# A change to a kernel

A Trainium2 kernel in raw Bass. Each change is traced through the code before it is run; then its result is given, and at the end why.

## The inputs

From the reference program:

~~~python
kernel_name = 'mk_gnn_preln_d1_gnn_r64_586c95'
~~~

The reference program's inputs, by name, type and shape:

~~~text
x: float32 [100000, 160]
src: int32 [25000]
dst: int32 [25000]
edge_attr_3: float32 [25000, 3]
edge_attr_64: float32 [25000, 64]
L0_gnn_W_skip0: float32 [64, 96]
L0_gnn_W_skip1: float32 [32, 32]
L0_gnn_W_nl0: float32 [64, 64]
L0_gnn_W_nl1: float32 [32, 32]
L0_gnn_W_fc1: float32 [64, 64]
L0_gnn_W_fc2: float32 [64, 224]
L0_gnn_W_out_s: float32 [96, 96]
L0_gnn_W_out_v: float32 [128, 32]
~~~

## The kernel

This version passes the check below. Parts that the changes do not touch are left out, as marked.

~~~python
from contextlib import ExitStack
import concourse.bass as bass
from concourse import mybir
ALU = mybir.AluOpType
ACT = mybir.ActivationFunctionType
F32 = mybir.dt.float32
F16 = mybir.dt.float16
BF16 = mybir.dt.bfloat16
I32 = mybir.dt.int32
AX_X = mybir.AxisListType.X
P = 128
EPS = 1e-5
def gnn_layer(nc, x, src, dst, edge_vec, edge_feat_t, w_skip0, w_skip1, w_nl0, w_nl1,
              w_fc1, w_fc2, w_out_s, w_out_v, out):
    N, F = x.shape
    S = w_skip0.shape[0]
    V = w_skip1.shape[0]
    SG = w_skip0.shape[1]
    W = w_fc2.shape[1]
    Z = SG + 3 * V
    assert (S, V, F, SG, W) == (64, 32, 160, 96, 224)
    ET, NT = src.shape
    GE = 4
    NG = NT // GE
    EF = w_fc1.shape[0]
    assert NT % GE == 0
    G = 8
    MN = P * G
    NM = -(-N // MN)
    LAST_P = (N - (NM - 1) * MN) // G
    assert N % G == 0
    BPM = G // 2
    NB = NM * BPM
    CAP = P // 2
    BR, BLOCK, BATCH = 20, 10, 5
# ... lines 36 to 38 left out
    LOCAL, NODE = Z, Z + 1
    TU = SG + 6 * V
    TS = 256
    messages = nc.dram_tensor("messages", (1 + ET * NT, MW), F32).ap()
    with ExitStack() as ctx:
        def sb(name, shape, dt=F32):
            return ctx.enter_context(nc.sbuf_tensor(name, shape, dt))
        def sem(name):
            return ctx.enter_context(nc.semaphore(name))
# ... lines 48 to 56 left out
        neg_half = sb("neg_half", [P, G])
# ... lines 58 to 90 left out
        wsk_a = sb("wsk_a", [P, SG + 2 * V])
        wsk_z = sb("wsk_z", [P, 4 * V])
        wnl_a = sb("wnl_a", [P, S + 2 * V])
# ... lines 94 to 96 left out
        wo_s = sb("wo_s", [S + V, SG])
        wo_v = sb("wo_v", [P, 2 * V])
        wo_u = sb("wo_u", [P, 2 * V])
# ... lines 100 to 102 left out
        both = sb("both", [ET, 2, BATCH])
# ... lines 104 to 109 left out
        msg = sb("msg", [ET, 2, GE, Z + V])
# ... lines 111 to 113 left out
        U, XU = 4, 8
        LV = 16
        SEED = 1597463007.0
        xb = sb("xb", [P, XU, G, F])
        n_stat = sb("n_stat", [P, 2, U * G, 6])
        n_sum = sb("n_sum", [P, 2, 5, U * G])
        n_seed = sb("n_seed", [P, 2, U * G], I32)
        n_step = sb("n_step", [P, 2, 2, U * G])
        n_rstd = sb("n_rstd", [P, 2, U * G])
        n_bias = sb("n_bias", [P, 2, U * G])
        nn = sb("nn", [P, 2, 2, F, 4])
        with ExitStack() as msg_ctx:
# ... lines 126 to 128 left out
            xg = sb_msg("xg", [P, D, GE, F])
# ... lines 130 to 134 left out
            hn = sb_msg("hn", [ET, 2, F, GE])
# ... lines 136 to 141 left out
            w4xv = sb_msg("w4xv", [ET, GE, 3, V])
            cr_a = sb_msg("cr_a", [ET, GE, 3, V])
            cr_b = sb_msg("cr_b", [ET, GE, 3, V])
            tpt = sb_msg("tpt", [P, 2, 3 * ET])
        RC = 10
        NC = NT // RC
        CREDIT = 2 * RC
        again = sb("again", [ET, 2, RC, MW])
        rel = sb("rel", [ET, 2, RC])
        macro_base = sb("macro_base", [ET, 1])
        iota_key = sb("iota_key", [ET, MN])
        key_hot = sb("key_hot", [ET, 2, MN])
        slot_m = sb("slot_m", [P, U, BPM], I32)
# ... lines 155 to 161 stand in the diff
        s_w = sem("s_w")
        s_clr = sem("s_clr")
        s_const = sem("s_const")
        s_gp_steps = sem("s_gp_steps")
        s_dve_steps = sem("s_dve_steps")
        s_tab = sem("s_tab")
        s_sqrt = sem("s_sqrt")
        s_wready = sem("s_wready")
        s_row0 = sem("s_row0")
        s_held = sem("s_held")
        b_hot = sem("b_hot")
        b_pre = sem("b_pre")
        b_rank = sem("b_rank")
# ... lines 175 to 208 left out
        e_w4xv = sem("e_w4xv")
        e_gp = sem("e_gp")
        e_tp = sem("e_tp")
        e_tt = sem("e_tt")
        e_ttsb = sem("e_ttsb")
        e_m = sem("e_m")
        e_msb = sem("e_msb")
        e_st = [sem("e_st0"), sem("e_st1")]
        class Nodes:
            def __init__(self, name):
                self.x = [sem(f"{name}_x{u}") for u in range(XU)]
                self.idx = sem(f"{name}_idx")
                self.g = [sem(f"{name}_g{u}") for u in range(U)]
# ... lines 222 to 232 stand in the diff
        FIRST, SECOND, OPEN, ROUNDS = "first", "second", "open", "rounds"
        main = Nodes("n")
        redo = Nodes("r")
        r_iota = sem("r_iota")
        r_key = sem("r_key")
        r_m = [sem("r_m0"), sem("r_m1")]
        r_rel = sem("r_rel")
        r_base = sem("r_base")
        r_used = sem("r_used")
        weight_loads = [(wfc2[0:EF, :], w_fc2), (wfc2[EF:2 * EF, :], w_fc2)]
        for j in range(2):
            part = slice(EF * j, EF * j + EF)
            weight_loads.append((wfc1[part, part], w_fc1))
        weight_loads += [(wo_s[:, :], w_out_s), (wo_u[S:2 * S, V:2 * V], w_out_v[0:S, :]),
                         (wo_u[0:2 * V, 0:V], w_out_v[S:S + 2 * V, :]),
                         (wsk_a[0:S, 0:SG], w_skip0), (wnl_a[0:S, 0:S], w_nl0)]
        for j in range(2):
            weight_loads.append((wo_v[2 * V * j:2 * V * j + 2 * V, V * j:V * j + V], w_out_v[S:S + 2 * V, :]))
            rows = slice(S + V * j, S + V * j + V)
            weight_loads += [(wsk_a[rows, SG + V * j:SG + V * j + V], w_skip1),
                             (wnl_a[rows, S + V * j:S + V * j + V], w_nl1)]
        for j in range(4):
            cols = slice(V * j, V * j + V)
            weight_loads += [(wsk_z[j:P:4, cols], w_skip1), (wnl_z[j:P:4, cols], w_nl1)]
        def wait(eng, s, value):
            if not (isinstance(value, int) and value <= 0):
                eng.wait_ge(s, value)
        def earlier(q, b, depth, per):
            return q // depth * per if isinstance(q, int) else (q - b) * (per // depth)
# ... lines 262 to 286 left out
        def macros(eng, body):
            full = (NM - 4 - XU) // XU
            for i in range(XU):
                body(i, i % XU)
            with eng.Fori(0, full) as r:
                for u in range(XU):
                    body(XU * r + (XU + u), u)
            for i in range(XU + XU * full, NM):
                body(i, i % XU)
        def macro_exists(i):
            return not isinstance(i, int) or 0 <= i < NM
        with ExitStack() as psum_ctx:
# ... lines 299 to 306 left out
            p_x = bank[2][0:ET, :].rearrange("p (t c) -> p t c", c=TS)[:, :, 0:F]
            p_m = bank[3][0:ET, 0:2 * (V + Z)].rearrange("p (t c) -> p t c", c=V + Z)
# ... lines 309 to 312 left out
            f_x = bank[3][0:ET, :].rearrange("p (t c) -> p t c", c=TS)[:, :, 0:F]
            q_t = [bank[h][:, 0:5 * P] for h in range(2)]
            q_z = [bank[2 + h][:, :].rearrange("p (t c) -> p t c", c=TS) for h in range(2)]
            block = psum_ctx.enter_context(nc.Block())
            @block.sync
            def _(sp):
# ... lines 319 to 330 left out
                def load_f(q, c):
                    wait(sp, e_h1, q - 1)
# ... lines 333 to 339 left out
                def nodes(n, every, parts=(FIRST, SECOND, OPEN, ROUNDS)):
                    def load_x(i, u):
                        rows = x[bass.ds(i * MN, MN), :].rearrange("(p g) f -> p g f", g=G)
                        sp.dma_start(xb[:, u, :, :], rows).then_inc(n.x[u], 16)
                    def load_last(u):
                        rows = x[(NM - 1) * MN:N, :].rearrange("(p g) f -> p g f", g=G)
                        sp.dma_start(xb[0:LAST_P, u, :, :], rows).then_inc(n.x[u], 16)
                    def store_o(i, u):
                        sp.wait_ge(n.res, i + 1)
                        if isinstance(i, int) and i == NM - 1:
                            rows = out[(NM - 1) * MN:N, :].rearrange("(p g) f -> p g f", g=G)
                            sp.dma_start(rows, ob[0:LAST_P, u % U, :, :]).then_inc(n.st[u % U], 16)
                        else:
                            rows = out[bass.ds(i * MN, MN), :].rearrange("(p g) f -> p g f", g=G)
                            sp.dma_start(rows, ob[:, u % U, :, :]).then_inc(n.st[u % U], 16)
                    if OPEN in parts:
                        for i in range(XU):
# ... lines 357 to 359 left out
                    def round_n(i, u):
                        if macro_exists(i - 1):
                            store_o(i - 1, (u + 7) % XU)
                        if isinstance(i, int) and i + 7 == NM - 1:
                            load_last((u + 7) % XU)
                        elif macro_exists(i + 7) and macro_exists(i - 1):
                            load_x(i + 7, (u + 7) % XU)
                        if every:
# ... lines 368 to 374 left out
                    store_o(NM - 1, (NM - 1) % XU)
                    for u in range(U):
                        sp.wait_ge(n.st[u], 16 * len(range(u, NM, U)))
# ... lines 378 to 384 left out
            def _(pool):
# ... lines 386 to 400 left out
                def gathers(q, b, tiles=range(GE)):
                    wait(pool, e_norm, q - D + 1)
# ... lines 403 to 413 left out
                def tile_b(t, k, q):
                    if k % BATCH == BATCH - 1:
# ... lines 416 to 419 left out
                        wait(pool, b_slot, (BR - BR // BATCH) * (q - 1) + k - k // BATCH)
# ... lines 421 to 423 left out
                        pool.tensor_tensor(evens[:, b, :], both[:, b, :], rounder[:], ALU.add).then_inc(b_split, 1)
                        pool.wait_ge(b_share, 2 * n + 1)
                        pool.tensor_tensor(share[:, b, :], share[:, b, :], first_slot[:, tiles], ALU.add).then_inc(b_share, 1)
# ... lines 427 to 432 left out
                        pool.tensor_tensor(slot[:, first:k + 1], evens[:, b, :], share[:, b, :], ALU.add).then_inc(b_dec, 1)
                        r = k % BLOCK
                        wait(pool, b_tab, t - BLOCK + 1)
# ... lines 436 to 447 left out
                def round_e(q, b):
# ... lines 449 to 452 left out
                    if within(q - 1):
# ... lines 454 to 456 left out
                        wait(pool, e_tp, p)
                        pool.tensor_tensor(cr_a[:, :, 0:2, :], w4xv[:, :, 1:3, :],
                                           h[:, :, 2:4].unsqueeze(3).to_broadcast((ET, GE, 2, V)), ALU.mult)
                        pool.tensor_tensor(cr_a[:, :, 2, :], w4xv[:, :, 0, :],
                                           h[:, :, 1:2].to_broadcast((ET, GE, V)), ALU.mult).then_inc(e_gp, 1)
                def nodes(n, every):
                    def fetch(i, u):
                        m = u % U
                        wait(pool, n.z, 2 * (i - U) + 2)
# ... lines 466 to 471 left out
                    if not every:
                        fetch(0, 0)
                        fetch(1, 1)
                    def round_n(i, u):
                        if macro_exists(i + 2) and not every:
                            fetch(i + 2, (u + 2) % XU)
# ... lines 478 to 485 left out
                with pool.If(pool.value_load(most_i[0:1, 0:1]) > CAP):
                    pool.iota(iota_i[:], pattern=[[1, 4], [G, P]], base=0, channel_multiplier=0).then_inc(r_iota, 1)
                    nodes(redo, True)
            @block.vector
            def _(dve):
# ... lines 491 to 495 left out
                for t in (wfc1, wo_v, wo_u, wsk_a, wsk_z, wnl_a, wnl_z, row0, zeros_w):
                    last = dve.memset(t[:], 0.0)
                link(last)
# ... lines 499 to 503 left out
                def rows_of(q, b):
                    wait(dve, e_x[b], earlier(q, b, D, 64))
# ... lines 506 to 515 left out
                link(dve.tensor_tensor(tmp_a[:], tmp_a[:], tmp_b[:], ALU.add))
                dve.tensor_tensor(bin_of[:], tmp_a[:], tmp_c[:], ALU.add)
                link(dve.tensor_scalar(tmp_b[:], src_i[:], 1, 1, ALU.logical_shift_right, ALU.bitwise_and))
                link(dve.tensor_copy(odd[:], tmp_b[:]))
                link(dve.tensor_scalar(weight[:], odd[:], W_ODD - W_EVEN, W_EVEN, ALU.mult, ALU.add))
                def layer_norm(rows, stat, sums, chain, base, done):
                    for t in range(rows.shape[1]):
                        last = dve.bn_stats(stat[:, t, :], rows[:, t, :])
                    last.then_inc(chain, 1)
                    dve.wait_ge(chain, base + 1)
                    dve.tensor_tensor(sums[:, 0, :], stat[:, :, 1], stat[:, :, 4], ALU.subtract)
                    dve.tensor_tensor(sums[:, 1, :], stat[:, :, 2], stat[:, :, 5], ALU.add)
                    dve.tensor_tensor(sums[:, 2, :], stat[:, :, 1], stat[:, :, 4], ALU.add).then_inc(chain, 1)
                    dve.wait_ge(chain, base + 2)
                    dve.tensor_tensor(sums[:, 3, :], sums[:, 0, :], sums[:, 0, :], ALU.mult)
                    dve.tensor_scalar(sums[:, 1, :], sums[:, 1, :], 1.0 / F, EPS, ALU.mult, ALU.add).then_inc(chain, 1)
                    dve.wait_ge(chain, base + 3)
                    dve.scalar_tensor_tensor(out=sums[:, 4, :], in0=sums[:, 3, :], scalar=0.25,
                                             in1=sums[:, 1, :], op0=ALU.mult, op1=ALU.add).then_inc(done, 1)
# ... lines 535 to 540 left out
                def stats_e(q, b):
                    dve.wait_ge(e_x[b], earlier(q, b, D, 64) + 64)
                    wait(dve, e_norm, q - D + 1)
# ... lines 544 to 546 left out
                def bins_of(t, k):
                    wait(dve, b_tab, t - BR + 1)
# ... lines 549 to 554 left out
                dve.tensor_scalar(unit[:], odd[:], 1.0 / W_ODD / W_EVEN - W_EVEN ** -2, W_EVEN ** -2, ALU.mult, ALU.add)
                dve.tensor_scalar(unit_odd[:], odd[:], SHARE / W_ODD / W_EVEN, None, ALU.mult)
                dve.tensor_scalar(sign[:], odd[:], -SHARE - 1.0, 1.0, ALU.mult, ALU.add)
# ... lines 558 to 561 left out
                link(dve.tensor_scalar(unit_of_slot[:], unit_of_slot[:], 1.0 / W_ODD - 1.0 / W_EVEN, 1.0 / W_EVEN,
                                       ALU.mult, ALU.add))
                link(dve.tensor_tensor(vec_sq[:], vec[:], vec[:], ALU.mult))
                link(dve.tensor_tensor(vec_d2[:], vec_sq[:, :, 0], vec_sq[:, :, 1], ALU.add))
                dve.tensor_tensor(vec_d2[:], vec_d2[:], vec_sq[:, :, 2], ALU.add).then_inc(s_tab, 1)
# ... lines 567 to 569 left out
                def tile_b(t, k, q):
                    if k % BLOCK == 3 and not (isinstance(t, int) and t < BR):
# ... lines 572 to 574 left out
                        dve.scalar_tensor_tensor(out=empty[:, r, :], in0=p_tab[r], scalar=0.0, in1=empty[:, r, :],
                                                 op0=ALU.is_equal, op1=ALU.add).then_inc(b_empty, 1)
                    wait(dve, b_rank, t - 1)
                    wait(dve, b_dec, BR // BATCH * q + k // BATCH + 1 - BR // BATCH)
                    dve.wait_ge(b_pre, t + 1)
                    dve.tensor_tensor_reduce(out=rank_junk[:, k % 2, :], in0=bin_hot[:, k, :], in1=p_cnt[k % 2], scale=1.0,
                                             scalar=0.0, op0=ALU.mult, op1=ALU.add,
# ... lines 582 to 586 left out
                    if isinstance(t, int) and t == BLOCK + BATCH:
                        stats_e(1, 1)
                    if isinstance(t, int) and t == BR - 1:
                        shift_e(0, 0)
                edge_tiles(dve, tile_b)
                dve.wait_ge(s_sqrt, 1)
                link(dve.reciprocal(vec_r[:], vec_r[:]))
                link(dve.tensor_tensor(vec_n[:, 0, :], vec_r[:], vec_d2[:], ALU.mult))
                link(dve.tensor_tensor(vec_n[:, 1, :], vec_n[:, 0, :], vec_r[:], ALU.mult))
                link(dve.tensor_scalar(vec_n[:, 0, :], vec_n[:, 1, :], -0.5, 1.5, ALU.mult, ALU.add))
                link(dve.tensor_tensor(vec_r[:], vec_r[:], vec_n[:, 0, :], ALU.mult))
                link(dve.tensor_tensor(hat[:, :, 0:3], vec[:], vec_r[:, :].unsqueeze(2).to_broadcast((ET, NT, 3)), ALU.mult))
                dve.tensor_copy(hat[:, :, 3], hat[:, :, 0]).then_inc(s_tab, 1)
# ... lines 600 to 612 stand in the diff
                dve.wait_ge(b_rows_sb, 1)
                for r in range(2):
                    dve.scalar_tensor_tensor(out=empty[:, r, :], in0=p_tab[r], scalar=0.0, in1=empty[:, r, :],
                                             op0=ALU.is_gt, op1=ALU.mult).then_inc(b_free, 1)
                def table():
                    dve.wait_ge(b_free, 3)
                    for r in range(2):
                        last = dve.scalar_tensor_tensor(out=tab_row[:, r, :], in0=empty[:, r, :], scalar=2.0 * BLOCK * ET,
                                                        in1=tab_row[:, r, :], op0=ALU.mult, op1=ALU.add)
                    last.then_inc(b_table, 1)
                    dve.wait_ge(b_table, 1)
                    dve.tensor_tensor(empty[:, 0, :], tab_row[:, 0, :], tab_row[:, 1, :], ALU.add).then_inc(b_table, 1)
                    dve.tensor_scalar(rest[:], whole[:], ROUND, None, ALU.add).then_inc(b_most, 1)
# ... lines 626 to 640 left out
                def products(p, c):
                    first = isinstance(p, int) and p == 0
                    rows = f_x if first else p_x
                    row_s, row_v = rows[:, :, 0:S], rows[:, :, S:F].rearrange("p t (i k) -> p t i k", i=3)
                    w = w_sb[:, c, :, :]
                    h3 = hat[:, bass.ds(p * GE, GE), 0:3].unsqueeze(3)
# ... lines 647 to 649 left out
                    wait(dve, e_gp, p)
                    wait(dve, e_tp, p)
                    wait(dve, e_tt, GE * (p - 1))
                    dve.tensor_tensor(w4xv[:], w[:, :, W - V:W].unsqueeze(2).to_broadcast((ET, GE, 3, V)),
                                      row_v, ALU.mult).then_inc(e_w4xv, 1)
                    dve.tensor_tensor(xvh[:], h3.to_broadcast((ET, GE, 3, V)), row_v, ALU.mult).then_inc(e_dot, 1)
                    parts = tp[:, c, :, SG:SG + 6 * V].rearrange("p t (i k) -> p t i k", i=3)
                    dve.tensor_tensor(tp[:, c, :, :].rearrange("p t (j k) -> p t j k", j=2)[:, :, :, 0:S],
                                      w[:, :, 0:2 * S].rearrange("p t (j k) -> p t j k", j=2),
                                      row_s.unsqueeze(2).to_broadcast((ET, GE, 2, S)), ALU.mult)
                    dve.tensor_tensor(parts[:, :, :, 0:V],
                                      w[:, :, 2 * S:2 * S + V].unsqueeze(2).to_broadcast((ET, GE, 3, V)),
                                      row_v, ALU.mult).then_inc(e_px, 1)
                    dve.wait_ge(e_dot, 3 * p + 1)
                    dve.tensor_tensor(dot[:, 0, :, :], xvh[:, :, 0, :], xvh[:, :, 1, :], ALU.add).then_inc(e_dot, 1)
                    dve.wait_ge(e_w4xv, p + 1)
                    dve.tensor_tensor(cr_b[:, :, 0, :], w4xv[:, :, 2, :], h[:, :, 1:2].to_broadcast((ET, GE, V)), ALU.mult)
                    dve.wait_ge(e_dot, 3 * p + 2)
                    dve.tensor_tensor(dot[:, 1, :, :], dot[:, 0, :, :], xvh[:, :, 2, :], ALU.add).then_inc(e_dot, 1)
                    dve.tensor_tensor(cr_b[:, :, 1:3, :], w4xv[:, :, 0:2, :],
                                      h[:, :, 2:4].unsqueeze(3).to_broadcast((ET, GE, 2, V)), ALU.mult).then_inc(e_cross, 1)
                    dve.wait_ge(e_dot, 3 * p + 3)
                    dve.tensor_tensor(tp[:, c, :, S:S + V], dot[:, 1, :, :],
                                      w[:, :, 2 * S + V:2 * S + 2 * V], ALU.mult)
# ... lines 674 to 677 left out
                def complete(p, c):
                    h3 = hat[:, bass.ds(p * GE, GE), 0:3].unsqueeze(3).to_broadcast((ET, GE, 3, V))
                    v = msg[:, c, :, SG:Z].rearrange("p t (i k) -> p t i k", i=3)
                    dve.wait_ge(e_msb, 2 * p + 2)
                    wait(dve, e_fix, p)
                    dve.tensor_tensor(hu[:], msg[:, c, :, Z:Z + V].unsqueeze(2).to_broadcast((ET, GE, 3, V)), h3,
                                      ALU.mult).then_inc(e_hu, 1)
                    dve.wait_ge(e_hu, p + 1)
                    dve.tensor_tensor(v, v, hu[:], ALU.add)
# ... lines 687 to 704 left out
                def nodes(n, every, parts=(FIRST, SECOND, OPEN, ROUNDS)):
                    def stats_n(i, u, first=0, last=G):
                        if first == 0:
                            dve.wait_ge(n.x[u], earlier(i, u, XU, 16) + 16)
                        for g in range(first, last):
                            done = dve.bn_stats(n_stat[:, u // U, u % U * G + g, :], xb[:, u, g, :])
                        if last == G and (u % U == U - 1 or isinstance(i, int) and i == NM - 1):
# ... lines 712 to 714 left out
                    def spread(i, u):
# ... lines 716 to 719 left out
                        dve.tensor_tensor(sums[:, 1, :], stat[:, :, 2], stat[:, :, 5], ALU.add)
                        dve.tensor_tensor(sums[:, 2, :], stat[:, :, 1], stat[:, :, 4], ALU.add).then_inc(n.root, 1)
                    def squares(i, u):
# ... lines 723 to 726 left out
                        dve.tensor_scalar(sums[:, 1, :], sums[:, 1, :], 1.0 / F, EPS, ALU.mult, ALU.add).then_inc(n.root, 1)
                    def variance(i, u):
# ... lines 729 to 731 left out
                        dve.scalar_tensor_tensor(out=sums[:, 4, :], in0=sums[:, 3, :], scalar=0.25, in1=sums[:, 1, :],
                                                 op0=ALU.mult, op1=ALU.add).then_inc(n.root, 1)
# ... lines 734 to 738 left out
                    def seed(i, u):
                        b, base = u // U, level(i, u)
                        wait(dve, n.norm, 2 * (i - U))
                        dve.wait_ge(n.root, base + 5)
                        dve.tensor_scalar(n_rstd[:, b, :].bitcast(I32), n_seed[:, b, :], -1.0, SEED, ALU.mult,
                                          ALU.add).then_inc(n.root, 2)
                    def root_a(i, u, k):
                        b, base = u // U, level(i, u) + 3 * k
                        y = n_rstd[:, b, :]
# ... lines 748 to 754 left out
                    def root_c(i, u, k):
                        b, base = u // U, level(i, u) + 3 * k
                        y = n_rstd[:, b, :]
                        dve.wait_ge(n.root, base + 9)
                        dve.scalar_tensor_tensor(out=y, in0=n_step[:, b, 1, :], scalar=1.5, in1=y,
                                                 op0=ALU.add, op1=ALU.mult).then_inc(n.root, 1)
                    def shift_n(i, u):
                        b, base = u // U, level(i, u)
                        dve.wait_ge(n.root, base + 16)
                        shift(n_bias[:, b, :], n_sum[:, b, :, :], n_rstd[:, b, :]).then_inc(n.ln, U)
                    def hot_n(i, u, half):
                        m = u % U
                        if half == 0:
                            dve.wait_ge(n.g[m], earlier(i, m, U, 64) + 64)
                            wait(dve, n.z, 2 * (i - 2) + 2)
                        bins = slice(2 * half, 2 * half + 2)
                        made = dve.tensor_tensor(hot[:, u % 2, bins, :], iota_local[:].unsqueeze(1).to_broadcast((P, 2, P)),
                                                 mg[:, m, bins, LOCAL:LOCAL + 1].to_broadcast((P, 2, P)), ALU.is_equal)
                        if half == 1:
                            made.then_inc(n.hot, 1)
                    def gate(i, u, h):
                        if h == 0:
                            wait(dve, n.st[u % U], earlier(i, u % U, U, 16))
# ... lines 778 to 788 stand in the diff
                        dve.tensor_tensor(o, o, xb[:, u, :, :], ALU.add).then_inc(n.res, 1)
                    def places(i):
                        def chunk(k, b):
                            c = i * NC + k
                            dve.wait_ge(r_m[b], (c + (2 if b == 0 else 1)) // 2 * 16 if isinstance(c, int)
                                        else (c + (2 if b == 0 else 1)) * 8)
                            dve.tensor_scalar(rel[:, b, :], again[:, b, :, NODE], macro_base[:, :], None,
                                              ALU.subtract).then_inc(r_rel, 1)
                            dve.wait_ge(r_rel, c + 1)
                            for t in range(RC):
                                m = c * RC + t
                                dve.wait_ge(r_used, m - 1 + CREDIT)
                                dve.tensor_scalar(key_hot[:, t % 2, :], iota_key[:], rel[:, b, t:t + 1], None,
                                                  ALU.is_equal).then_inc(n.hot, 1)
# ... lines 803 to 808 stand in the diff
                    if SECOND in parts:
                        stats_n(2, 2)
                        stats_n(3, 3)
                        spread(0, 0)
                        stats_n(4, 4, 0, 4)
                        squares(0, 0)
                        stats_n(4, 4, 4, 6)
                        variance(0, 0)
                        stats_n(4, 4, 6, 7)
                        halve(0, 0)
                        stats_n(4, 4, 7, 8)
                        seed(0, 0)
                        stats_n(5, 5, 0, 1)
                        for k in range(3):
                            root_a(0, 0, k)
                            stats_n(5, 5, 2 * k + 1, 2 * k + 2)
                            root_b(0, 0, k)
# ... lines 826 to 831 stand in the diff
                        stats_n(7, 7)
                    if ROUNDS not in parts:
                        return
                    if not every:
                        hot_n(0, 0, 0)
                        hot_n(0, 0, 1)
                    def round_n(i, u):
                        before, after = (u + 7) % XU, (u + 1) % XU
                        j, w = i + 2, (u + 2) % XU
                        extract = u % U == 2 and macro_exists(j)
                        s, v = i + 6, (u + 6) % XU
                        measure = macro_exists(s) and macro_exists(i - 2)
                        if macro_exists(i - 1):
# ... lines 845 to 850 stand in the diff
                            residual(i - 1, before)
                        if extract:
                            variance(j, w)
                        if macro_exists(i + 1) and not every:
                            hot_n(i + 1, after, 0)
                            if extract:
                                halve(j, w)
                            hot_n(i + 1, after, 1)
                        elif extract:
                            halve(j, w)
                        if extract:
                            seed(j, w)
                            if measure:
# ... lines 864 to 889 left out
                        if every:
# ... lines 891 to 895 left out
                    gate(NM - 1, (NM - 1) % XU, 1)
                    residual(NM - 1, (NM - 1) % XU)
# ... lines 898 to 900 left out
                with dve.If(dve.value_load(most_i[0:1, 0:1]) > CAP):
                    dve.wait_ge(r_iota, 1)
                    for g in range(2):
                        dve.tensor_scalar(iota_key[:, 512 * g:512 * g + 512], iota_i[0:ET, :], float(4 * g), None, ALU.add)
# ... lines 905 to 908 left out
            def _(act):
                act.wait_ge(s_tab, 1)
                act.activation(vec_r[:], vec_d2[:], ACT.Sqrt).then_inc(s_sqrt, 1)
                def norm_e(q, b, tiles):
                    act.wait_ge(e_ln, q + 1)
                    wait(act, e_t, q - 1)
                    for t in tiles:
                        last = act.activation(hn[:, b % 2, :, t], xg[0:ET, b, t, :], ACT.Relu,
                                              bias=e_bias[:, b, t:t + 1], scale=e_rstd[:, b, t:t + 1])
                    if GE - 1 in tiles:
                        last.then_inc(e_norm, 1)
                act.wait_ge(b_const, 1)
                def tile_b(t, k, q):
                    if k % BATCH < BATCH - 1:
                        done, s = (BR - BR // BATCH) * q + k - k // BATCH, (k - k // BATCH) % 2
                        act.wait_ge(b_dec, BR // BATCH * q + k // BATCH + 1)
                        act.activation(off_slot[:, s, :], iota_slot[0:ET, :], ACT.Abs, bias=slot[:, k:k + 1],
                                       scale=-1.0).then_inc(b_off, 1)
                        wait(act, b_tab, t - BLOCK + 1)
                        act.wait_ge(b_off, done + 1)
                        r = k % BLOCK
                        act.activation(slot_v[:, r, :], off_slot[:, s, :], ACT.Relu, bias=row_no[:, r:r + 1],
                                       scale=neg_row[:, r:r + 1]).then_inc(b_slot, 1)
# ... lines 932 to 944 left out
                for r in range(2):
                    last = act.activation(tab_row[:, r, :], p_tab[r], ACT.Copy, scale=unit_of_slot[:, 0:1])
                last.then_inc(b_rows_sb, 1)
                def round_e(q, b):
                    c = b % 2
                    first = isinstance(q, int) and q == 0
                    def take(t):
                        p = q - 2
                        if within(p):
                            act.wait_ge(e_tt, GE * p + t + 1)
                            wait(act, e_m, GE * p + t - 1)
                            act.activation(tpt[:, t % 2, :], p_tt, ACT.Copy).then_inc(e_ttsb, 1)
                    def put(p, c, j):
                        if within(p):
                            act.wait_ge(e_m, GE * p + 2 * j + 2)
                            if j == 0:
                                wait(act, e_st[c], earlier(p, c, 2, 16))
                            act.activation(msg[:, c, 2 * j:2 * j + 2, :], p_m, ACT.Copy).then_inc(e_msb, 1)
                    if within(q) and not first:
                        act.wait_ge(e_t, q + 1)
                        wait(act, e_xs, q - 1)
# ... lines 966 to 968 left out
                    if within(q) and not first:
                        act.wait_ge(e_h1, q + 1)
                        wait(act, e_w, q)
# ... lines 972 to 974 left out
                        norm_e(q + 1, (b + 1) % D, range(0, 2))
                    take(2)
                    put(q - 2, c, 0)
                    if within(q + 1):
                        norm_e(q + 1, (b + 1) % D, range(2, 4))
                    take(3)
                    if within(q) and not first:
                        act.wait_ge(e_w, q + 1)
                        wait(act, e_tp, q - 1)
                        act.activation(w_sb[:, c, :, :], p_w, ACT.Copy).then_inc(e_wsb, 1)
                    if isinstance(q, int) and q == NG + 2:
                        nodes(main, False, (OPEN,))
                def nodes(n, every, parts=(FIRST, SECOND, OPEN, ROUNDS)):
# ... lines 988 to 994 stand in the diff
                        last.then_inc(n.norm, 1)
                    def evacuate(i, h):
# ... lines 997 to 1006 stand in the diff
                        act.activation(slot_m[:, m, :], slots_i[:, bass.ds(i * BPM, BPM)], ACT.Copy).then_inc(n.idx, 1)
                    if OPEN in parts:
                        norm(0, 0, 0)
                        norm(0, 0, 1)
                        if not every:
                            act.wait_ge(b_fin, 1)
                            for i in range(U):
                                rows_of(i, i)
                    if ROUNDS not in parts:
                        return
# ... lines 1017 to 1034 stand in the diff
                with act.If(act.value_load(most_i[0:1, 0:1]) > CAP):
                    nodes(redo, True)
            @block.tensor
            def _(pe):
                pe.wait_ge(b_hot, 1)
                for o in (*p_cnt, *p_tab):
                    pe.matmul(o, zeros_h[0:ET, 0:o.shape[0]], zeros_h[0:ET, :], start=True, stop=False,
                              skip_group_check=True)
                def count(k, tri, of, stop=False):
                    return pe.matmul(p_cnt[k % 2], tri[:], bin_hot[:, of % BR, :], start=False, stop=stop,
                                     skip_group_check=True)
                def table(t, k, q):
                    if k % BLOCK == 0:
                        wait(pe, b_empty, 2 * q + k // BLOCK - 1)
# ... lines 1049 to 1053 left out
                    pe.matmul(p_tab[k // BLOCK % 2], slot_v[:, k % BLOCK, :], bin_hot[:, k, :], start=False, stop=closing,
                              skip_group_check=True).then_inc(b_tab, 1)
                idt = ident[0:ET, 0:ET]
                def turn_first():
# ... lines 1058 to 1060 left out
                    pe.transpose(f_t[:, GE, :], hn[:, 0, P:F, :], idt).then_inc(e_t, 1)
# ... lines 1062 to 1066 left out
                def weights_first():
                    pe.wait_ge(e_hid, 1)
                    for t in (0, 2, 1, 3):
                        part = slice(EF * (t // 2), EF * (t // 2) + EF)
                        last = pe.matmul(f_w[:, t, :], hid[part, t % 2 * ET:(t % 2 + 1) * ET], wfc2[part, :],
                                         start=True, stop=True)
                    last.then_inc(e_w, 1)
# ... lines 1074 to 1076 left out
                def rows(to, c):
                    for t in range(GE):
                        pe.matmul(to[:, t, 0:P], ht[:, c, t, :], wnl_a[:],
                                  start=(t % 2 == 0), stop=True, skip_group_check=True)
                        if t % 2 == 1:
                            j = t // 2
                            last = pe.matmul(to[:, 2 * j:2 * j + 2, P:F], ht[:, c, GE, :],
                                             wnl_z[:, 2 * V * j:2 * V * j + 2 * V],
                                             start=False, stop=True, skip_group_check=True)
                    return last
# ... lines 1087 to 1111 left out
                TURN = (0, SG, SG + P)
                def turn_rows(q, c):
                    pe.wait_ge(e_norm, q + 1)
                    wait(pe, e_ht, q)
                    wait(pe, e_hid, q)
                    for t in range(GE):
                        pe.transpose(p_t[:, t, :], hn[:, c, 0:P, t], idt)
                    pe.transpose(p_t[:, GE, :], hn[:, c, P:F, :], idt).then_inc(e_t, 1)
                def round_e(q, b):
                    p, c = q - 2, b % 2
                    first = isinstance(q, int) and q == 0
                    def turn(t, p=p, c=c):
# ... lines 1124 to 1127 left out
                        wait(pe, e_ttsb, GE * p + t)
                        for i in range(3):
                            last = pe.transpose(p_tt[:, i * ET:(i + 1) * ET], tp[:, c, t, TURN[i]:TURN[i] + P], idt)
                        last.then_inc(e_tt, 1)
                    def project(t):
# ... lines 1133 to 1137 left out
                        if t % 2 == 0:
                            wait(pe, e_msb, 2 * p + t // 2)
                        a = tpt[:, t % 2, :]
                        pe.matmul(p_m[:, t % 2, 0:SG], a[0:SG, 0:ET], wo_s[:], start=(t % 2 == 0), stop=True,
                                  skip_group_check=True)
                        pe.matmul(p_m[:, t % 2, SG:SG + 2 * V], a[:, ET:2 * ET], wo_v[:], start=False, stop=True,
                                  skip_group_check=True)
                        last = pe.matmul(p_m[:, t % 2, SG + 2 * V:Z + V], a[:, 2 * ET:3 * ET], wo_u[:],
                                         start=False, stop=True, skip_group_check=True)
                        last.then_inc(e_m, 1)
                    def weights(tiles):
                        if not within(q) or first:
                            return
                        if 0 in tiles:
                            pe.wait_ge(e_hid, q + 1)
                            wait(pe, e_wsb, q)
                        for t in tiles:
                            part = slice(EF * (t // 2), EF * (t // 2) + EF)
                            last = pe.matmul(p_w[:, t, :], hid[part, t % 2 * ET:(t % 2 + 1) * ET], wfc2[part, :],
                                             start=True, stop=True)
                        if GE - 1 in tiles:
                            last.then_inc(e_w, 1)
                    if within(q) and not first:
                        pe.wait_ge(e_f[c], earlier(q, c, 2, 16) + 16)
# ... lines 1162 to 1167 left out
                    project(1)
                    weights((1, 3))
                    turn(3)
                    project(2)
                    if within(q + 1):
                        turn_rows(q + 1, 1 - c)
                    project(3)
                    turn(0, p + 1, 1 - c)
                    if within(q) and not first:
                        wait(pe, e_px, q)
                        rows(p_x, c).then_inc(e_xs, 1)
                groups(pe, round_e)
                pe.wait_ge(e_msb, 2 * NG)
# ... lines 1181 to 1186 stand in the diff
                        pe.transpose(q_t[h][:, 4 * P:5 * P], nn[:, u % 2, h, P:F, :], ident[:]).then_inc(n.t, 1)
                    def skip(i, h):
# ... lines 1189 to 1202 stand in the diff
                            slots = slice(CAP * (t // 2), CAP * (t // 2) + CAP)
                            pair = 2 * h + t % 2
                            last = pe.matmul(q_z[h][:, t, 0:Z], hot[slots, u % 2, pair, :], mg[slots, u % U, pair, 0:Z],
                                             start=False, stop=True, skip_group_check=True)
                        last.then_inc(n.z, 1)
                    def add_every(i):
                        def chunk(k, b):
                            for t in range(RC):
                                pe.wait_ge(n.hot, (i * NC + k) * RC + t + 1)
                                for g in range(G):
                                    last = pe.matmul(q_z[g // 4][:, g % 4, 0:Z], key_hot[:, t % 2, g * P:g * P + P],
                                                     again[:, b, t, 0:Z], start=False, stop=True, skip_group_check=True)
                                last.then_inc(r_used, 1)
                        chunks(pe, chunk)
                        for h in range(2):
                            pe.matmul(q_z[h][:, 0, 0:Z], zeros_w[:], again[:, 0, 0, 0:Z], start=False, stop=True,
                                      skip_group_check=True).then_inc(n.z, 1)
                    turn(0, 0, 0)
                    def round_n(i, u):
                        turn(i, u, 1)
                        skip(i, 0)
                        if not every:
                            add(i, u, 0)
                        if macro_exists(i + 1):
                            turn(i + 1, (u + 1) % XU, 0)
                        skip(i, 1)
                        if every:
                            add_every(i)
                        else:
                            add(i, u, 1)
# ... lines 1233 to 1271 left out
~~~

## The check

Each version is built for the chip and then run in the instruction-level simulator with its race detector on. The run must end, and the outputs must be finite and agree with the reference within bounds. A version can fail by a data race, a semaphore race, a deadlock, NaN or inf, wrong values, a read of memory that it has not written, or a refusal by the build. The simulator fills memory that was never written with NaN and refuses most reads of bytes that still belong to an earlier tile.

## Change 1, to the kernel above

~~~diff
--- before.py
+++ after.py
@@ -155,7 +155,7 @@
         mg = sb("mg", [P, U, BPM, MW])
         hot = sb("hot", [P, 2, BPM, P])
         nt = sb("nt", [P, 2, 5 * P])
-        sg = sb("sg", [P, 2, 4, SG])
+        sg = sb("sg", [P, 2, 4, V])
         ob = sb("ob", [P, U, G, F])
         s_in = sem("s_in")
         s_pad = sem("s_pad")
@@ -222,11 +222,13 @@
                 self.root = sem(f"{name}_root")
                 self.ln = sem(f"{name}_ln")
                 self.norm = sem(f"{name}_norm")
+                self.norm_d = sem(f"{name}_norm_d")
                 self.t = sem(f"{name}_t")
                 self.ht = sem(f"{name}_ht")
                 self.hot = sem(f"{name}_hot")
                 self.z = sem(f"{name}_z")
                 self.sg = sem(f"{name}_sg")
+                self.fs = sem(f"{name}_fs")
                 self.mul = sem(f"{name}_mul")
                 self.res = sem(f"{name}_res")
                 self.st = [sem(f"{name}_st{u}") for u in range(U)]
@@ -600,13 +602,15 @@
                 dve.wait_ge(s_tab, 2)
                 dve.wait_ge(s_w, 16 * len(weight_loads))
                 dve.tensor_scalar(wo_s[:], wo_s[:], 1.0 / 32.0, None, ALU.mult)
-                dve.tensor_scalar(wo_u[S:2 * S, :], wo_u[S:2 * S, :], 3.0 ** 0.5 / 32.0, None, ALU.mult)
-                dve.tensor_scalar(wo_u[0:V, :], wo_u[0:V, :], 1.0 / 32.0, None, ALU.mult)
-                dve.tensor_scalar(wo_u[V:2 * V, :], wo_u[V:2 * V, :], 1.5 ** 0.5 / 32.0, None, ALU.mult)
+                dve.tensor_scalar(wo_u[S:2 * S, :], wo_u[S:2 * S, :], 3.0 ** 0.5 / 64.0, None, ALU.mult)
+                dve.tensor_scalar(wo_u[0:V, :], wo_u[0:V, :], 1.0 / 64.0, None, ALU.mult)
+                dve.tensor_scalar(wo_u[V:2 * V, :], wo_u[V:2 * V, :], 1.5 ** 0.5 / 64.0, None, ALU.mult)
                 for j in range(2):
                     same, cross = slice(2 * V * j, 2 * V * j + V), slice(2 * V * j + V, 2 * V * j + 2 * V)
-                    dve.tensor_scalar(wo_v[same, :], wo_v[same, :], 1.0 / 32.0, None, ALU.mult)
-                    last = dve.tensor_scalar(wo_v[cross, :], wo_v[cross, :], 1.5 ** 0.5 / 32.0, None, ALU.mult)
+                    dve.tensor_scalar(wo_v[same, :], wo_v[same, :], 1.0 / 64.0, None, ALU.mult)
+                    last = dve.tensor_scalar(wo_v[cross, :], wo_v[cross, :], 1.5 ** 0.5 / 64.0, None, ALU.mult)
+                dve.tensor_scalar(wsk_a[:, SG:F], wsk_a[:, SG:F], 0.5, None, ALU.mult)
+                last = dve.tensor_scalar(wsk_z[:], wsk_z[:], 0.5, None, ALU.mult)
                 last.then_inc(s_wready, 1)
                 dve.wait_ge(b_tab, NT)
                 dve.tensor_scalar(whole[:], p_cnt[(NT - 1) % 2], 1.0 / W_EVEN, None, ALU.mult).then_inc(b_free, 1)
@@ -778,11 +782,12 @@
                         dve.wait_ge(n.sg, 2 * i + h + 1)
                         z = q_z[h]
                         o = ob[:, u % U, 4 * h:4 * h + 4, :]
-                        dve.tensor_tensor(o[:, :, 0:S], z[:, :, 0:S], sg[:, h, :, 0:S], ALU.mult)
-                        dve.tensor_tensor(o[:, :, S:F].rearrange("p t (i k) -> p t i k", i=3),
-                                          z[:, :, SG:Z].rearrange("p t (i k) -> p t i k", i=3),
-                                          sg[:, h, :, S:SG].unsqueeze(2).to_broadcast((P, 4, 3, V)),
-                                          ALU.mult).then_inc(n.mul, 1)
+                        dve.wait_ge(n.fs, 2 * i + h + 1)
+                        for j in range(3):
+                            part = slice(SG + V * j, SG + V * j + V)
+                            last = dve.scalar_tensor_tensor(out=o[:, :, S + V * j:S + V * j + V], in0=sg[:, h, :, :], scalar=1.0,
+                                                            in1=z[:, :, part], op0=ALU.add, op1=ALU.mult)
+                        last.then_inc(n.mul, 1)
                     def residual(i, u):
                         dve.wait_ge(n.mul, 2 * i + 2)
                         o = ob[:, u % U, :, :]
@@ -803,6 +808,12 @@
                         chunks(dve, chunk)
                         dve.tensor_scalar(macro_base[:], macro_base[:], float(MN), None, ALU.add).then_inc(r_base, 1)
                         dve.wait_ge(r_base, i + 1)
+                    def norm_last(i, u):
+                        wait(dve, n.t, 2 * (i - 2) + 1)
+                        dve.wait_ge(n.ln, i - u % U + U)
+                        c = u % U * G + 3
+                        dve.tensor_scalar(nn[:, u % 2, 0, :, 3], xb[:, u, 3, :], n_rstd[:, u // U, c:c + 1],
+                                          n_bias[:, u // U, c:c + 1], ALU.mult, ALU.add).then_inc(n.norm_d, 1)
                     if FIRST in parts:
                         stats_n(0, 0)
                         stats_n(1, 1)
@@ -826,6 +837,7 @@
                             stats_n(5, 5, 2 * k + 2, 2 * k + 3)
                             root_c(0, 0, k)
                         shift_n(0, 0)
+                        norm_last(0, 0)
                         stats_n(5, 5, 7, 8)
                     if OPEN in parts:
                         stats_n(6, 6)
@@ -845,6 +857,8 @@
                             gate(i - 1, before, 1)
                         if extract:
                             spread(j, w)
+                        if macro_exists(i + 1):
+                            norm_last(i + 1, after)
                         if extract:
                             squares(j, w)
                         if macro_exists(i - 1):
@@ -988,7 +1002,7 @@
                     def norm(i, u, h):
                         act.wait_ge(n.ln, i - u % U + U)
                         wait(act, n.t, 2 * (i - 2) + h + 1)
-                        for g in range(4 * h, 4 * h + 4):
+                        for g in range(4 * h, 4 * h + 3 + h):
                             c = u % U * G + g
                             last = act.activation(nn[:, u % 2, h, :, g % 4], xb[:, u, g, :], ACT.Relu,
                                                   bias=n_bias[:, u // U, c:c + 1], scale=n_rstd[:, u // U, c:c + 1])
@@ -997,10 +1011,13 @@
                         act.wait_ge(n.t, 2 * i + h + 1)
                         wait(act, n.z, 2 * i + h - 1)
                         act.activation(nt[:, h, :], q_t[h], ACT.Relu).then_inc(n.ht, 1)
-                    def sigmoids(i, h):
+                    def gates(i, u, h):
+                        if h == 0:
+                            wait(act, n.st[u % U], earlier(i, u % U, U, 16))
                         act.wait_ge(n.z, 2 * i + h + 1)
                         wait(act, n.mul, 2 * i + h - 1)
-                        act.activation(sg[:, h, :, :], q_z[h][:, :, 0:SG], ACT.Sigmoid).then_inc(n.sg, 1)
+                        act.activation(sg[:, h, :, :], q_z[h][:, :, S:SG], ACT.Tanh, scale=0.5).then_inc(n.sg, 1)
+                        act.activation(ob[:, u % U, 4 * h:4 * h + 4, 0:S], q_z[h][:, :, 0:S], ACT.Silu).then_inc(n.fs, 1)
                     def rows_of(i, u):
                         m = u % U
                         wait(act, n.g[m], earlier(i, m, U, 64))
@@ -1017,18 +1034,18 @@
                     evacuate(0, 0)
                     def round_n(i, u):
                         if macro_exists(i - 1):
-                            sigmoids(i - 1, 1)
+                            gates(i - 1, (u + 7) % XU, 1)
                         evacuate(i, 1)
                         if macro_exists(i + 1):
                             norm(i + 1, (u + 1) % XU, 0)
-                        sigmoids(i, 0)
+                        gates(i, u, 0)
                         if macro_exists(i + 1):
                             evacuate(i + 1, 0)
                             norm(i + 1, (u + 1) % XU, 1)
                         if macro_exists(i + 4) and not every:
                             rows_of(i + 4, (u + 4) % XU)
                     macros(act, round_n)
-                    sigmoids(NM - 1, 1)
+                    gates(NM - 1, (NM - 1) % XU, 1)
                 groups(act, round_e)
                 nodes(main, False, (ROUNDS,))
                 act.wait_ge(b_fin, 1)
@@ -1181,6 +1198,8 @@
                 def nodes(n, every):
                     def turn(i, u, h):
                         pe.wait_ge(n.norm, 2 * i + h + 1)
+                        if h == 0:
+                            pe.wait_ge(n.norm_d, i + 1)
                         wait(pe, n.ht, 2 * i + h - 1)
                         for t in range(4):
                             pe.transpose(q_t[h][:, t * P:(t + 1) * P], nn[:, u % 2, h, 0:P, t], ident[:])
@@ -1189,14 +1208,24 @@
                         z = q_z[h]
                         pe.wait_ge(n.ht, 2 * i + h + 1)
                         wait(pe, n.mul, 2 * i + h - 1)
-                        for t in range(4):
-                            pe.matmul(z[:, t, 0:F], nt[:, h, t * P:(t + 1) * P], wsk_a[:], start=(t % 2 == 0),
-                                      stop=False, skip_group_check=True)
-                            if t % 2 == 1:
-                                j = t // 2
-                                pe.matmul(z[:, 2 * j:2 * j + 2, F:Z], nt[:, h, 4 * P:5 * P],
-                                          wsk_z[:, 2 * V * j:2 * V * j + 2 * V],
-                                          start=False, stop=every, skip_group_check=True)
+                        def scalars(t, start):
+                            pe.matmul(z[:, t, 0:SG], nt[0:S, h, t * P:(t + 1) * P], wsk_a[0:S, 0:SG],
+                                      start=start, stop=False, skip_group_check=True)
+                        def vectors(t, start):
+                            pe.matmul(z[:, t, SG:F], nt[S:P, h, t * P:(t + 1) * P], wsk_a[S:P, SG:F],
+                                      start=start, stop=False, skip_group_check=True)
+                        vectors(0, True)
+                        scalars(2, True)
+                        vectors(1, False)
+                        scalars(3, False)
+                        for j in range(2):
+                            pe.matmul(z[:, 2 * j:2 * j + 2, F:Z], nt[:, h, 4 * P:5 * P],
+                                      wsk_z[:, 2 * V * j:2 * V * j + 2 * V], start=False, stop=every,
+                                      skip_group_check=True)
+                        scalars(0, False)
+                        vectors(2, False)
+                        scalars(1, False)
+                        vectors(3, False)
                     def add(i, u, h):
                         pe.wait_ge(n.hot, i + 1)
                         for t in (0, 2, 1, 3):
~~~

### Trace

**Step 1. Hunks.**
- H1: `sg` shrinks to [P,2,4,V].
- H2: new semaphores `norm_d`, `fs`.
- H3: `wo_u`, `wo_v` scales halved; `wsk_a[:, SG:F]` and `wsk_z` times 0.5; `s_wready` moves to the last of these.
- H4: DVE `gate` waits `n.fs`; three `scalar_tensor_tensor` read `sg`, PSUM `z`, write `ob[..., S:F]`; scalar multiply removed.
- H5: `norm_last` on DVE writes `nn[:, u%2, 0, :, 3]`; waits `n.t`, `n.ln`; increments `norm_d`.
- H6, H7: calls `norm_last(0,0)` in SECOND and `norm_last(i+1, after)` per round.
- H8: ACT `norm` skips g=3.
- H9, H10: `sigmoids` becomes `gates`: Tanh into `sg`, Silu into `ob[..., 0:S]`, waits `n.st`.
- H11: PE `turn` waits `norm_d` for h=0.
- H12: `skip` split into K=64 matmuls on `q_z[h]`, reordered.

**Step 2. Arithmetic (H3, H4, H9).** sigmoid(g) = (1+tanh(g/2))/2. The gate computes `(sg + 1.0) * z`, so z columns 96:192 must be half. Skip part: `wsk_a[:, 96:160]` and `wsk_z` (z columns 160:192) are halved. Message part: in `project`, `wo_v` fills message columns 96:160 and `wo_u` fills 160:224, including the u part `Z:Z+V` that `complete` adds to the vectors; all are halved. `wo_s` (columns 0:96) keeps 1/32. Silu(z[0:64]) equals z·sigmoid(z). The values agree.

**Step 3. Is Relu lost in `norm_last`?** It computes `x*rstd + bias` with no Relu. The transposes only move data, and `evacuate` applies `ACT.Relu` to all of `q_t[h]`, so column t=3 is rectified there. Index `c = u % U * G + 3` matches g=3, h=0. Both pointer scalars are fp32 SBUF. H8: h=0 gives range(0,3), h=1 gives range(4,8); coverage of `nn` is complete.

**Step 4. `s_wready` (H3).** The new multiplies follow `wait_ge(s_w, 16*len(weight_loads))`, which covers the `wsk` loads. They touch tensors disjoint from their neighbours. The increment sits on the last instruction as before; the consumer's wait is left out. PE's `skip` runs after `pe.wait_ge(e_msb, 2 * NG)`, far behind `project`, which needs the same semaphore's weights.

**Step 5. `nn` hazards (H5, H7, H11).** Write of macro i into `nn[:, i%2, 0]` against the read by `turn(i-2, ·, 0)`, which brings `n.t` to 2(i-2)+1: the wait is exactly that. i=0,1: values -3, -1, skipped; i=2: 1; i=9: 15. `norm_d` counts one per macro: i=0 gives 1, i=1 gives 2, and `turn` waits i+1. `n.ln`: `shift_n` adds U=4 per batch; i=0..3 need 4, i=4 needs 8. `norm_last(4)` runs in round 3, while `extract` for j=4 runs in round 2 (`u % U == 2`); the `shift_n` call itself is in left-out lines 891 to 895. The batch's `n_rstd` overwrite in `seed(i)` waits `n.norm` 2(i-U) for ACT; for DVE's own read, many `n.root`, `n.mul` waits lie between. ACT writes columns 0..2 and DVE column 3 of the same `nn` rows: different 4-byte elements.

**Step 6. Deadlock from new waits?** DVE round i: `gate(i-1,1)` needs `fs` 2i from ACT's first call of round i, which needs `z` 2i and `mul` 2i-2+1, both from round i-1. `norm_last(i+1)` needs `n.t` 2i-1 from `turn(i-1,0)`, long done. PE `turn(i+1,0)` needs `norm_d` i+2, issued early in DVE round i, before `gate(i,0)`. ACT `gates(i,u,0)` waits `st[u%U]` to i//4·16, the store of macro i-4, issued in SP round i-3. No cycle shows in the printed lines.

**Step 7. `ob` writes from ACT (H9).** h=0 waits the store of i-4; h=1 of the same macro comes later in ACT's stream, behind that wait. `residual` waits `n.mul` 2i+2, and each `mul` increment follows `wait_ge(n.fs, ...)`, so Silu's writes are complete. `sg` reuse is held by `wait(act, n.mul, 2*i+h-1)`.

**Step 8. ACT against DVE on PSUM.** Silu reads `q_z[h]` after `n.sg` rises. DVE waits `n.fs` before reading `z`, so the two engines never overlap there. PE's next `skip` waits `n.mul`, behind `fs`. Each `scalar_tensor_tensor` has one PSUM input, which is legal.

**Step 9. Layout of `q_z` (H12).** With TS=256, each t spans 1 KiB, and `z[:, t]` runs to t=3, so `q_z[h]` spans 4 KiB: t=0,1 in a 2 KiB bank A, t=2,3 in bank B. The old `start=(t % 2 == 0)` agrees with this. New starts: `vectors(0, True)` clears A, `scalars(2, True)` clears B. All later matmuls write disjoint columns with cleared bits: A gets t0 96:160, t1 96:160, t0/t1 160:192, t0 0:96, t1 0:96; B likewise. Every column 0:192 is written once before `add` accumulates. The split is exact, since `wsk_a[S:P, 0:SG]` and `wsk_a[0:S, SG:F]` are zero from the memset.

**Step 10. Row tiles in one bank?** `scalars` uses partitions 0:64, `vectors` 64:128: two row tiles. The Trainium skill (PSUM — Partial Sum Buffer) states that different row tiles must not write one bank at the same time and that software has to keep them apart. Sequence, tile and bank:
1. vectors(0): high, A
2. scalars(2): low, B
3. vectors(1): high, A
4. scalars(3): low, B
5. j=0: full 128 rows, A
6. j=1: full 128 rows, B
7. scalars(0): low, A
8. vectors(2): high, B
9. scalars(1): low, A
10. vectors(3): high, B

Within 1–4 and within 7–10 each bank sees one tile only. Bank A changes from high (3) to low (7), bank B from low (4) to high (8), and both changes have full-array matmuls 5 and 6 between them. The Trainium skill (TensorE: Matmul & The Clock Gate) states that matmuls start and end in program order, and that concurrency is between distinct row groups; 5 and 6 share row groups with both tiles.

**Step 11. Boundary with `add`.** `add` order (0,2,1,3): t=0 uses slots 0:64 (low, A), t=2 slots 64:128 (high, B), t=1 low A, t=3 high B. That continues the pairing of 7–10, so the join is clean. Next comes `turn` (full transposes into `q_t`), or `skip` of the other h, in other banks. After `add(i,u,1)`, the next write to `q_z[1]` waits `n.mul`, which follows `n.z` and so completion of the earlier tiles.

**Step 12. Redo path.** `add_every` uses ET rows from partition 0; if ET ≤ 64 its writes to bank B follow high-tile matmul 10. It runs only when `most_i > CAP`. ET and the calls of SECOND for `redo` are left out. `stop=every` on 5 and 6 precedes further `start=False` writes; the PSUM page says the last flag has no effect on hardware.

**Step 13. Weighing.** No fault certain on every schedule was found. The riskiest new access is the change of row tile on banks A and B between matmuls 3/4 and 7/8, closed by the two full-row `wsk_z` matmuls placed between them. Second is the DVE write to `nn`, closed by `wait(dve, n.t, 2 * (i - 2) + 1)` and `pe.wait_ge(n.norm_d, i + 1)`. If a failure came, a bank conflict would be likeliest. The forecast is a pass.

Verdict before the run: it passes the check (chance of passing: 72 in 100).

### Result

The version failed with a data race.

~~~text
PsumBankConflict: PSUM bank conflict (core 0): PE WRITE(bank2) and the earlier PE WRITE(bank2) both use PSUM bank 4, partitions 0-31, and nothing orders them: the earlier instruction is PE instruction #2816 and engine PE is only synchronized with PE instructions through #2808. PSUM collision: two Tensor Engine matmuls from different row tiles (stationary operands at SBUF partitions 64 and 0, tiling mode 64x128) write the same PSUM bank quadrant (partitions 0-127 and 0-127) without ordering. The PE array runs different row tiles of one tiling mode concurrently; on trn2 this is NRT error 1004 (PSUM_COLLISION) at 4 or more fp32 columns per matmul and silently wrong sums at 1-2 columns.
Prior Instruction I-13715 :  PE Matmult out=[dt.float32@bank2_set+352:[[1024, 128], [1, 64]]] in=[dt.float32@wsk_a_set+10336:[[160, 64], [1, 64]], dt.float32@nt_set+82048:[[1280, 64], [1, 128]]] start_tensor_calc=False stop_tensor_calc=False tile_size=(64, 128) tile_position=(64, 0) 
Current Instruction I-13719 :  PE Matmult out=[dt.float32@bank2_set:[[1024, 128], [1, 96]]] in=[dt.float32@wsk_a_set:[[160, 64], [1, 96]], dt.float32@nt_set:[[1280, 64], [1, 128]]] start_tensor_calc=False stop_tensor_calc=False tile_size=(64, 128) tile_position=(0, 0) 
~~~

## Trying a fix

The message names two TensorE writes to PSUM bank 4. The earlier, #2816, writes `bank2` from element 352 = 256 + 96 with operands at partition 64: `vectors(1, False)`. The current one writes from element 0 with operands at partition 0: `scalars(0, False)`. Step 10 lists this change of row tile but takes the full-row `wsk_z` matmuls between them for an order. They are none: PE has waited only for PE work through #2808, and `skip` has no wait after `n.mul`. The reordering in `skip` set this off. `scalars(3, False)` followed by `vectors(2, False)` has the same slip in the other bank. A repair can make PE wait for completion of the first four matmuls before the second group. One increment on the fourth covers both banks and keeps the half-row tiles.

~~~diff
--- before.py
+++ after.py
@@ -230,4 +230,5 @@
                 self.sg = sem(f"{name}_sg")
                 self.fs = sem(f"{name}_fs")
+                self.half = sem(f"{name}_half")
                 self.mul = sem(f"{name}_mul")
                 self.res = sem(f"{name}_res")
@@ -1210,6 +1211,6 @@
                         wait(pe, n.mul, 2 * i + h - 1)
                         def scalars(t, start):
-                            pe.matmul(z[:, t, 0:SG], nt[0:S, h, t * P:(t + 1) * P], wsk_a[0:S, 0:SG],
-                                      start=start, stop=False, skip_group_check=True)
+                            return pe.matmul(z[:, t, 0:SG], nt[0:S, h, t * P:(t + 1) * P], wsk_a[0:S, 0:SG],
+                                             start=start, stop=False, skip_group_check=True)
                         def vectors(t, start):
                             pe.matmul(z[:, t, SG:F], nt[S:P, h, t * P:(t + 1) * P], wsk_a[S:P, SG:F],
@@ -1218,9 +1219,10 @@
                         scalars(2, True)
                         vectors(1, False)
-                        scalars(3, False)
+                        scalars(3, False).then_inc(n.half, 1)
                         for j in range(2):
                             pe.matmul(z[:, 2 * j:2 * j + 2, F:Z], nt[:, h, 4 * P:5 * P],
                                       wsk_z[:, 2 * V * j:2 * V * j + 2 * V], start=False, stop=every,
                                       skip_group_check=True)
+                        pe.wait_ge(n.half, 2 * i + h + 1)
                         scalars(0, False)
                         vectors(2, False)
~~~

Each `skip` adds one to `n.half`, and calls run h=0, h=1 per macro, so `2 * i + h + 1` is exactly the current call's count. Matmuls complete in order, so the increment on `scalars(3, False)` also covers `vectors(1, False)`. The wait needs only earlier PE work and cannot deadlock. The following `add` keeps the same tile per bank. Two more semaphores should fit. The remaining risk is a second fault in the Silu, Tanh or redo path that the early stop hid. Chance of passing: 83 in 100.

The patched version passed the check.

The patched version passes, so the run confirms that a PE wait between the two groups of `skip` is enough for the check; it was not run on a chip. The patch cures the fault. The wait is one repair, not the only one: going back to full-row matmuls in `skip` would also remove the change of row tile. "The reordering in `skip` set this off" is wrong: the split into 64-row matmuls made the row tiles, and in any order both of them write each bank.

## Why change 1 failed

The Trainium skill (PSUM — Partial Sum Buffer) decides the case: different row tiles may not write one bank at the same time, and software has to synchronise them. Disjoint columns do not help. Before the change, `skip` used all 128 rows for every matmul, and `add` kept one row tile per bank.

On trn2 such an overlap gives error 1004. Whether the three intervening matmuls happen to separate these two writes on a chip was not run.

The trace in hindsight. Step 10 listed the exact pair ("Bank A changes from high (3) to low (7)") and closed it with "5 and 6 share row groups with both tiles". It assumed that an intervening full-row matmul acts as a barrier. The TensorE page that Step 10 names gives ordered starts and ordered ends, and says that one matmul's drain overlaps the next one's fill. That does not make matmul 3 finish before matmul 7 starts. The suspicion should have stayed open, and Step 13 repeated the false closure.

Step 6 miscounts: `gates(i - 1, ·, 1)` waits for `n.mul` at 2i-2, not "2i-2+1". Its conclusion stands.

Step 8 says that Silu reads `q_z[h]` "after `n.sg` rises". No wait on `n.sg` precedes Silu in ACT's stream, so nothing orders that. DVE's wait on `n.fs` keeps the two engines apart, and the conclusion stands.

Step 12's concern, `add_every` following `vectors(3)`, remains in the patched version for `q_z[1]`. For `q_z[0]` the new wait in `skip(i, 1)` comes between and orders it, because matmuls complete in order. The concern depends on ET, whose value is not printed, and no run shows it.

To carry over. When matmuls use fewer than all rows of the array, as after a split at partitions 0 and 64, list the row tile of each write per 2 KiB PSUM bank and 32-partition quadrant. At every change there between row tiles of one tiling mode, look for a PE wait or an explicit drain that can pass only after the earlier matmul has completed. A wait may be on that matmul's own semaphore, as with `n.half`, or on one reached through other engines, as `n.mul` follows `n.z`. Program order and full-row matmuls in between do not count as that synchronisation.
